# A change to a kernel

A Trainium2 kernel in Tile. Each change is traced through the code before it is run; then its result is given, and at the end why.

## The inputs

From the reference program:

~~~python
kernel_name = 'mk_decoder_postln_d2_seqx_r8_086ed8'
~~~

The reference program's inputs, by name, type and shape:

~~~text
x: float32 [32, 56, 128]
ctx_1024: float32 [32, 1500, 128]
L0_attn_wq: float32 [128, 128]
L0_attn_bq: float32 [128]
L0_attn_wk: float32 [128, 128]
L0_attn_bk: float32 [128]
L0_attn_wv: float32 [128, 128]
L0_attn_bv: float32 [128]
L0_attn_wo: float32 [128, 128]
L0_attn_bo: float32 [128]
L0_xattn_Wk: float32 [128, 128]
L0_xattn_Wv: float32 [128, 128]
L0_xattn_bv: float32 [128]
L0_xattn_Wq: float32 [128, 128]
L0_xattn_bq: float32 [128]
L0_xattn_Wo: float32 [128, 128]
L0_xattn_bo: float32 [128]
L0_ffn_w_up: float32 [8, 512, 128]
L0_ffn_w_down: float32 [8, 128, 512]
L0_ffn_b_up: float32 [8, 512]
L0_ffn_b_down: float32 [8, 128]
L0_ffn_w_router: float32 [8, 128]
L1_attn_ln_g: float32 [128]
L1_attn_ln_b: float32 [128]
L1_attn_mix_w: float32 [128, 1, 3]
L1_attn_mix_b: float32 [128]
L1_attn_Wi: float32 [128, 128]
L1_attn_bi: float32 [128]
L1_attn_Wsin: float32 [128, 32]
L1_attn_bsin: float32 [32]
L1_attn_Wd: float32 [128, 32]
L1_attn_bd: float32 [32]
L1_attn_Wsel: float32 [128, 32]
L1_attn_bsel: float32 [32]
L1_attn_Wso: float32 [32, 128]
L1_attn_bso: float32 [128]
L1_attn_Wg: float32 [128, 128]
L1_attn_bg: float32 [128]
L1_attn_Wout: float32 [128, 128]
L1_attn_bout: float32 [128]
L1_xattn_ln_gamma: float32 [128]
L1_xattn_ln_beta: float32 [128]
L1_xattn_w_q: float32 [128, 1024]
L1_xattn_w_kv: float32 [128, 2048]
L1_xattn_w_out: float32 [1024, 128]
L1_xattn_b_out: float32 [128]
L1_xattn_gate: float32 [1]
L1_ffn_shared_gate: float32 [256, 128]
L1_ffn_shared_up: float32 [256, 128]
L1_ffn_shared_down: float32 [128, 256]
L1_ffn_gate_w: float32 [8, 128, 256]
L1_ffn_up_w: float32 [8, 128, 256]
L1_ffn_down_w: float32 [8, 256, 128]
L1_ffn_router_w: float32 [8, 128]
L1_ffn_routing_bias: float32 [8]
~~~

## The kernel

This version passes the check below.

~~~python
import math
from contextlib import ExitStack
import concourse.bass as bass
import concourse.tile as tile
from concourse import mybir
from concourse.masks import make_identity
from concourse._compat import with_exitstack
F32 = mybir.dt.float32
AF = mybir.ActivationFunctionType
ALU = mybir.AluOpType
AX = mybir.AxisListType
B, S, D, SK = 32, 56, 128, 1500
G = 4
NG = B // G
T = G * S
NJ = G // 2
TP = 2 * S
H0, DH0, WIN = 16, 8, 32
H1, DH1 = 16, 64
E = 8
U0, U1 = 512, 256
SD = 32
PK, CK = 125, 12
NS, CS = 3, 4
EPS = 1e-5
NEG = -1.0e30
SQ = [
    "wq0", "wk0", "wv0", "wo0", "xq0", "xk0", "xv0", "xo0", "wi1", "wg1", "wout1",
]
C_SIN = len(SQ) * D
C_DEC = C_SIN + SD
C_SEL = C_DEC + SD
C_R0 = C_SEL + SD
C_R1 = C_R0 + E
N_SQ = C_R1 + E
VEC = [
    "bq0", "bk0", "bv0", "xbq0", "xbv0", "lng1", "lnb1", "mixb1", "mw0", "mw1", "mw2",
    "bi1", "bg1", "bso1", "xg1", "xb1",
]
C_BUP = len(VEC)
N_VEC = C_BUP + E * U0 // D
SVEC = ["bsin1", "bdec1", "bsel1"]
ROW = ["bo0", "xbo0", "bout1", "xbo1"]
C_RB = len(ROW) * D
C_GATE = C_RB + E
N_ROW = C_GATE + 1
CYCLE = 1 / 2400
MATMUL_MIN, TRANSPOSE = 0.23, 0.145
PRE_US, POST_US = 93.0, 31.0
BLOCKS = ((0, 512), (512, 384))
@with_exitstack
def decoder_kernel(
    ctx: ExitStack,
    tc: tile.TileContext,
    x: bass.AP,
    mem: bass.AP,
    sq_w: bass.AP,
    vecs: bass.AP,
    svecs: bass.AP,
    rows: bass.AP,
    wup0: bass.AP,
    wdn0: bass.AP,
    bdn0: bass.AP,
    wso1: bass.AP,
    heads1: bass.AP,
    shared1: bass.AP,
    gate1: bass.AP,
    up1: bass.AP,
    down1: bass.AP,
    out: bass.AP,
):
    nc = tc.nc
    PSUM = bass.MemoryType.PSUM
    P = 128
    NQ = H1 * S
    const = ctx.enter_context(tc.tile_pool(name="const", bufs=1))
    p_s = ctx.enter_context(tc.tile_pool(name="p_s", bufs=3, space=PSUM))
    p_v = ctx.enter_context(tc.tile_pool(name="p_v", bufs=2, space=PSUM))
    p_t = ctx.enter_context(tc.tile_pool(name="p_t", bufs=1, space=PSUM))
    p_f = ctx.enter_context(tc.tile_pool(name="p_f", bufs=2, space=PSUM))
    dram = ctx.enter_context(tc.tile_pool(name="dram", bufs=1, space=bass.MemoryType.DRAM))
    def bank(pool, tag):
        return pool.tile([P, 512], F32, tag=tag, name=tag)
    clock = {"pe": 0.0}
    def mm(ps, lhsT, rhs, start=True, stop=True):
        nc.tensor.matmul(ps, lhsT=lhsT, rhs=rhs, start=start, stop=stop)
        n = math.prod(rhs.shape[1:])
        clock["pe"] += max(4 * n * CYCLE + 0.016, MATMUL_MIN)
    def tr(ps, in_):
        k = in_.shape[0]
        nc.tensor.transpose(ps, in_, ident[:k, :k])
        clock["pe"] += TRANSPOSE
    ident = const.tile([P, P], F32, name="ident")
    make_identity(nc, ident)
    sq = const.tile([P, N_SQ], F32, name="sq")
    nc.sync.dma_start(sq[:, : 4 * D], sq_w[:, : 4 * D])
    vec = const.tile([P, N_VEC], F32, name="vec")
    nc.sync.dma_start(vec, vecs)
    row = const.tile([P, N_ROW], F32, name="row")
    nc.sync.dma_start(row, rows.to_broadcast([P, N_ROW]))
    svec = const.tile([SD, len(SVEC)], F32, name="svec")
    nc.sync.dma_start(svec, svecs)
    wso = const.tile([SD, D], F32, name="wso")
    nc.sync.dma_start(wso, wso1)
    bdn = const.tile([E, D], F32, name="bdn")
    nc.sync.dma_start(bdn, bdn0)
    w_sh = const.tile([P, 3 * U1], F32, name="w_sh")
    m1 = const.tile([P, H1, D], F32, name="m1")
    n1 = const.tile([P, H1, D], F32, name="n1")
    cxN = [const.tile([PK, CK, D + 1], F32, name=f"cxN{i}") for i in range(2)]
    amN = [const.tile([PK, CK, D + 1], F32, name=f"amN{i}") for i in range(2)]
    amT = const.tile([P, CK * PK], F32, name="amT")
    for t in (*cxN, *amN):
        nc.gpsimd.memset(t[:, :, D : D + 1], 1.0)
    memT = [dram.tile([P, CK * PK], F32, tag=f"memT{b}", name=f"memT{b}") for b in range(B)]
    qo = [const.tile([P, 2, NQ], F32, name=f"qo{i}") for i in range(3)]
    qpad = const.tile([P, G, 64], F32, name="qpad")
    nc.gpsimd.memset(qpad, 0.0)
    hp = const.tile([P, G, S + 2], F32, name="hp")
    nc.gpsimd.memset(hp, 0.0)
    def sqw(name):
        i = SQ.index(name)
        return sq[:, i * D : (i + 1) * D]
    def vcol(name):
        i = VEC.index(name)
        return vec[:, i : i + 1]
    def rowb(name):
        i = ROW.index(name)
        return row[:TP, i * D : (i + 1) * D]
    hmask = const.tile([P, H0], F32, name="hmask")
    nc.gpsimd.memset(hmask, 1.0)
    nc.gpsimd.affine_select(
        out=hmask, in_=hmask, compare_op=ALU.is_ge, fill=0.0, base=0,
        pattern=[[-DH0, H0]], channel_multiplier=1,
    )
    nc.gpsimd.affine_select(
        out=hmask, in_=hmask, compare_op=ALU.is_ge, fill=0.0, base=DH0 - 1,
        pattern=[[DH0, H0]], channel_multiplier=-1,
    )
    hmask4 = const.tile([P, 4], F32, name="hmask4")
    nc.vector.tensor_reduce(hmask4, hmask.rearrange("p (g r) -> p r g", g=4), AX.X, ALU.max)
    vmask = const.tile([P, 4, 32], F32, name="vmask")
    nc.gpsimd.memset(vmask, 1.0)
    for base, sign, op in ((0, 1, ALU.is_ge), (DH0 - 1, -1, ALU.is_ge)):
        nc.gpsimd.affine_select(
            out=vmask, in_=vmask, compare_op=op, fill=0.0, base=base,
            pattern=[[-sign * DH0, 4], [sign, 32]], channel_multiplier=0,
        )
    wmask = const.tile([TP, TP], F32, name="wmask")
    nc.gpsimd.memset(wmask, 0.0)
    for base, step, mult in ((WIN, -1, 1), (WIN, 1, -1)):
        nc.gpsimd.affine_select(
            out=wmask, in_=wmask, compare_op=ALU.is_ge, fill=NEG, base=base,
            pattern=[[step, TP]], channel_multiplier=mult,
        )
    nc.gpsimd.affine_select(
        out=wmask[:, :S], in_=wmask[:, :S], compare_op=ALU.is_ge, fill=NEG,
        base=S - 1, pattern=[[0, S]], channel_multiplier=-1,
    )
    nc.gpsimd.affine_select(
        out=wmask[:, S:], in_=wmask[:, S:], compare_op=ALU.is_ge, fill=NEG,
        base=-S, pattern=[[0, S]], channel_multiplier=1,
    )
    eid = const.tile([TP, NJ, E], F32, name="eid")
    nc.gpsimd.iota(
        eid, pattern=[[0, NJ], [1, E]], base=0, channel_multiplier=0,
        allow_small_or_imprecise_dtypes=True,
    )
    eid_far = const.tile([TP, NJ, E], F32, name="eid_far")
    nc.gpsimd.tensor_scalar(eid_far, eid, float(E), None, ALU.add)
    mhalf = const.tile([P, 1], F32, name="mhalf")
    nc.gpsimd.memset(mhalf, -0.5)
    tgate = const.tile([P, 1], F32, name="tgate")
    nc.scalar.activation(tgate, row[:, C_GATE : C_GATE + 1], AF.Tanh)
    gbias = const.tile([TP, D], F32, name="gbias")
    nc.gpsimd.tensor_scalar(gbias, rowb("xbo1"), tgate[:TP], None, ALU.mult)
    hbg = const.tile([P, 1], F32, name="hbg")
    nc.gpsimd.tensor_scalar(hbg, vcol("bg1"), 0.5, None, ALU.mult)
    hsv = const.tile([SD, len(SVEC)], F32, name="hsv")
    nc.gpsimd.tensor_scalar(hsv, svec, 0.5, None, ALU.mult)
    hwso = const.tile([SD, D], F32, name="hwso")
    nc.gpsimd.tensor_scalar(hwso, wso, 0.5, None, ALU.mult)
    def fold_heads(hw):
        for dst, a, b, sc in ((m1, 0, 1, DH1**-0.5), (n1, 2, 3, 1.0)):
            for q in range(2):
                for par in range(2):
                    ps = bank(p_f, "f")
                    r0 = par * DH1
                    for i in range(4):
                        mm(
                            ps[:, i * D : (i + 1) * D],
                            hw[r0 : r0 + DH1, a, 4 * q + i, :],
                            hw[r0 : r0 + DH1, b, 4 * q + i, :],
                        )
                    nc.vector.tensor_scalar_mul(
                        dst[:, 8 * q + par : 8 * q + 8 : 2, :],
                        ps.rearrange("p (h d) -> p h d", h=4), sc,
                    )
                    yield
    sbig = ctx.enter_context(tc.tile_pool(name="sbig", bufs=1))
    mid = ctx.enter_context(tc.tile_pool(name="mid", bufs=1))
    work = ctx.enter_context(tc.tile_pool(name="work", bufs=2))
    tiny = ctx.enter_context(tc.tile_pool(name="tiny", bufs=4))
    wst = ctx.enter_context(tc.tile_pool(name="wst", bufs=2))
    def wide_tile(tag, bufs=1):
        return work.tile([P, T], F32, tag=tag, name=tag, bufs=bufs)
    def tok_tile(tag, bufs=2):
        return work.tile([TP, D], F32, tag=tag, name=tag, bufs=bufs)
    def big_tile(i):
        return mid.tile([P, H0 * TP], F32, tag=f"big{i}", name=f"big{i}")
    def hidden_tile():
        return mid.tile([P, U0 // D, T], F32, tag="hT", name="hT", bufs=2)
    def pair(t, j):
        return t[:, j * TP : (j + 1) * TP]
    def linear(lhsT, rhs, n, m=P):
        ps = bank(p_f, "f")
        mm(ps[:m, :n], lhsT, rhs)
        return ps[:m, :n]
    def affine(out, in_, bias, scale=1.0):
        nc.scalar.activation(out, in_, AF.Identity, bias=bias, scale=scale)
    def transposed(tiles):
        ps = bank(p_f, "f")
        for j, t in enumerate(tiles):
            tr(pair(ps, j), t)
        return ps[:, :T]
    def to_features(tiles, tag):
        t = wide_tile(tag)
        nc.vector.tensor_copy(t, transposed(tiles))
        return t
    def moments(r):
        st = tiny.tile([TP, 6], F32, tag="st", name="st")
        nc.vector.bn_stats(st, r)
        mv = tiny.tile([TP, 2], F32, tag="mv", name="mv")
        nc.vector.bn_aggr(mv, st)
        return mv
    def scaled(r, mv, mul, add, tag, bufs=2):
        rs = tiny.tile([TP, 1], F32, tag="rs", name="rs")
        nc.gpsimd.tensor_scalar(rs, mv[:, 1:2], mul, add, ALU.mult, ALU.add)
        nc.gpsimd.tensor_tensor(rs, rs, mhalf[:TP], ALU.pow)
        y = tok_tile(tag, bufs)
        nc.vector.tensor_scalar(y, r, mv[:, 0:1], rs, ALU.subtract, ALU.mult)
        return y
    def normalize(r, tag, bufs=2):
        return scaled(r, moments(r), 1.0, EPS, tag, bufs)
    def normalize_twice(r, tag, bufs=2):
        mv = moments(r)
        h = scaled(r, mv, 1.0 + EPS, EPS * EPS, "h")
        return scaled(r, mv, 1.0, EPS, tag, bufs), h
    def plus(a, b, tag="r"):
        r = tok_tile(tag)
        nc.vector.tensor_tensor(r, a, b, ALU.add)
        return r
    def ahead(a, b, tag="res"):
        r = tok_tile(tag)
        nc.gpsimd.tensor_tensor(r, a, b, ALU.add)
        return r
    obias = const.tile([TP, D], F32, name="obias")
    nc.vector.tensor_tensor(
        obias, linear(vcol("bv0").to_broadcast([P, TP]), sqw("wo0"), D, TP), rowb("bo0"), ALU.add
    )
    HOP, NORM, LOAD = 2.5, 6.0, 14.0
    def self_attention(xs):
        xT = to_features(xs, "xT")
        res = [ahead(t, obias) for t in xs]
        yield HOP
        qT, kT, oT = wide_tile("qT0"), wide_tile("kT0"), wide_tile("oT0")
        affine(qT, linear(sqw("wq0"), xT, T), vcol("bq0"))
        yield 0
        affine(kT, linear(sqw("wk0"), xT, T), vcol("bk0"))
        yield 0
        vs, kbs = [], []
        for j in range(NJ):
            v = hidden_tile().rearrange("p u t -> p (u t)")[:TP, : H0 * 32]
            v = v.rearrange("p (h f) -> p h f", h=H0)
            nc.vector.tensor_tensor(
                v.rearrange("p (i r) f -> p i r f", i=4),
                linear(pair(xT, j), sqw("wv0"), D, TP)
                .rearrange("p (i f) -> p i f", i=4).unsqueeze(2).to_broadcast([TP, 4, 4, 32]),
                vmask[:TP].unsqueeze(1).to_broadcast([TP, 4, 4, 32]),
                ALU.mult,
            )
            kb = mid.tile([P, 4, TP], F32, tag="kb", name="kb", bufs=2)
            nc.gpsimd.tensor_tensor(
                kb,
                pair(kT, j).unsqueeze(1).to_broadcast([P, 4, TP]),
                hmask4.unsqueeze(2).to_broadcast([P, 4, TP]),
                ALU.mult,
            )
            vs.append(v)
            kbs.append(kb)
            yield HOP
        w = 4 * TP
        for j in range(NJ):
            s = big_tile(0)[:TP]
            s3 = s.rearrange("p (h k) -> p h k", h=H0)
            mx = tiny.tile([TP, H0], F32, tag="mx16", name="mx16")
            for i0 in (0, 2):
                pss = []
                for i in (i0, i0 + 1):
                    r = slice(32 * i, 32 * i + 32)
                    ps = bank(p_f, "f")
                    mm(ps[:TP, :w], pair(qT, j)[r], kbs[j][r].rearrange("p h k -> p (h k)"))
                    pss.append(ps)
                for i, ps in zip((i0, i0 + 1), pss):
                    c = slice(4 * i, 4 * i + 4)
                    nc.vector.scalar_tensor_tensor(
                        s3[:, c, :],
                        ps[:TP, :w].rearrange("p (h k) -> p h k", h=4),
                        DH0**-0.5,
                        wmask.unsqueeze(1).to_broadcast([TP, 4, TP]),
                        ALU.mult, ALU.add,
                    )
                    nc.vector.tensor_reduce(mx[:, c], s3[:, c, :], AX.X, ALU.max)
                    nc.gpsimd.tensor_tensor(
                        s3[:, c, :], s3[:, c, :],
                        mx[:, c].unsqueeze(2).to_broadcast([TP, 4, TP]), ALU.subtract,
                    )
                    nc.scalar.activation(
                        s[:, i * w : (i + 1) * w], s[:, i * w : (i + 1) * w], AF.Exp
                    )
                yield 0
            yield 2.5
            st = big_tile(1)[:TP]
            st3 = st.rearrange("p (h q) -> p h q", h=H0)
            for i in range(4):
                ps = bank(p_f, "f")
                for h in range(4):
                    tr(ps[:TP, h * TP : (h + 1) * TP], s3[:, 4 * i + h, :])
                nc.scalar.copy(st[:, i * w : (i + 1) * w], ps[:TP, :w])
                yield 0
            yield HOP
            pz = bank(p_f, "f")
            for r in range(4):
                for i in range(4):
                    mm(
                        pz[32 * i : 32 * i + 32, :TP], vmask[:TP, r, :], st3[:, 4 * i + r, :],
                        start=(r == 0), stop=(r == 3),
                    )
            po = bank(p_f, "f")
            for r in range(4):
                for i in range(4):
                    mm(
                        po[32 * i : 32 * i + 32, :TP], vs[j][:, 4 * i + r, :],
                        st3[:, 4 * i + r, :], start=(r == 0), stop=(r == 3),
                    )
            rz = work.tile([P, TP], F32, tag="o0", name="o0", bufs=1)
            nc.vector.reciprocal(rz, pz[:, :TP])
            nc.vector.tensor_tensor(pair(oT, j), po[:, :TP], rz, ALU.mult)
            yield HOP
        ys = []
        for j in range(NJ):
            ys.append(normalize(plus(linear(pair(oT, j), sqw("wo0"), D, TP), res[j]), "y"))
            yield 0
        yield NORM
        return ys
    def load_x0(p, g):
        for i in range(2):
            b = g * G + 2 * p + i
            nc.sync.dma_start(cxN[i][:, :, :D], mem[b].rearrange("(p c) d -> p c d", p=PK))
    def cross_attention_0(xs, g):
        xT = to_features(xs, "xT")
        res = [ahead(t, rowb("xbo0")) for t in xs]
        yield HOP
        qp, oT, vT = wide_tile("qT0"), wide_tile("oT0"), wide_tile("kT0")
        affine(qp, linear(sqw("xq0"), xT, T), vcol("xbq0"))
        yield HOP
        nc.scalar.mul(
            qpad[:, :, :S],
            linear(sqw("xk0"), qp, T).rearrange("p (b s) -> p b s", b=G),
            1.0 / math.sqrt(D),
        )
        w = CS * PK
        for p in range(NJ):
            cxT = [big_tile(i) for i in range(2)]
            for i in range(2):
                for k in range(NS):
                    ps = bank(p_f, "f")
                    for c in range(CS):
                        tr(ps[:, c * PK : (c + 1) * PK], cxN[i][:, k * CS + c, :D])
                    copy = nc.vector.tensor_copy if k == 1 else nc.scalar.copy
                    copy(cxT[i][:, k * w : (k + 1) * w], ps[:, :w])
                    yield 0
                nc.sync.dma_start(memT[g * G + 2 * p + i], cxT[i][:, : CK * PK])
            yield 0.4
            pr = cxT[0]
            mx = tiny.tile([P, NS], F32, tag="mx", name="mx")
            for k in range(NS):
                ps = bank(p_f, "f")
                for i in range(2):
                    mm(
                        ps[64 * i : 64 * i + 64, :w], qpad[:, 2 * p + i, :],
                        cxT[i][:, k * w : (k + 1) * w],
                    )
                nc.scalar.copy(pr[:, k * w : (k + 1) * w], ps[:, :w])
                nc.vector.tensor_reduce(
                    mx[:, k : k + 1], pr[:, k * w : (k + 1) * w], AX.X, ALU.max
                )
                yield 0
            nm = tiny.tile([P, 1], F32, tag="nm", name="nm")
            nc.vector.tensor_reduce(nm, mx, AX.X, ALU.max, negate=True)
            for k in range(NS):
                nc.scalar.activation(
                    pr[:, k * w : (k + 1) * w], pr[:, k * w : (k + 1) * w], AF.Exp, bias=nm
                )
            yield 5.0
            pt = cxT[1][:PK, : CK * P].rearrange("p (c q) -> p c q", c=CK)
            for k in range(NS):
                ps = bank(p_f, "f")
                for c in range(CS):
                    lo = (k * CS + c) * PK
                    tr(ps[:PK, c * P : (c + 1) * P], pr[:, lo : lo + PK])
                copy = nc.scalar.copy if k == 1 else nc.vector.tensor_copy
                copy(
                    pt[:, k * CS : (k + 1) * CS, :],
                    ps[:PK].rearrange("p (c q) -> p c q", c=CS),
                )
                yield 0
            yield 0.8
            po = bank(p_f, "f")
            for c in range(CK):
                for i in range(2):
                    mm(
                        po[64 * i : 64 * i + 64, : D + 1], pt[:, c, 64 * i : 64 * i + 64],
                        cxN[i][:, c, :], start=(c == 0), stop=(c == CK - 1),
                    )
            rz = tiny.tile([P, 1], F32, tag="rz", name="rz")
            nc.vector.reciprocal(rz, po[:, D : D + 1])
            o = work.tile([P, D], F32, tag="ao0", name="ao0")
            nc.scalar.activation(o, po[:, :D], AF.Copy, scale=rz)
            if p + 1 < NJ:
                load_x0(p + 1, g)
            elif g + 1 < NG:
                load_x0(0, g + 1)
            yield 2.5
            ps = bank(p_f, "f")
            tr(ps[:, :P], o)
            nc.vector.tensor_copy(
                pair(oT, p).rearrange("p (b s) -> p b s", b=2),
                ps[:, :P].rearrange("p (b s) -> p b s", b=2)[:, :, :S],
            )
            yield LOAD if p + 1 < NJ else HOP
        affine(vT, linear(sqw("xv0"), oT, T), vcol("xbv0"))
        yield HOP
        ys = []
        for j in range(NJ):
            ys.append(normalize(plus(linear(pair(vT, j), sqw("xo0"), D, TP), res[j]), "y"))
            yield 0
        yield NORM
        return ys
    def top2(lg):
        def col(tag):
            return tiny.tile([TP, NJ], F32, tag=tag, name=tag, bufs=2)
        def all_(tag):
            return tiny.tile([TP, NJ, E], F32, tag=tag, name=tag, bufs=2)
        def wide_of(c):
            return c.unsqueeze(2).to_broadcast([TP, NJ, E])
        picks = []
        for n in range(2):
            m = col(f"m{n}")
            nc.vector.tensor_reduce(m, lg, AX.X, ALU.max)
            eq = all_("eq")
            nc.vector.tensor_tensor(eq, lg, wide_of(m), ALU.is_equal)
            nc.vector.scalar_tensor_tensor(eq, eq, -float(E), eid_far, ALU.mult, ALU.add)
            first = col("first")
            nc.vector.tensor_reduce(first, eq, AX.X, ALU.min)
            hot = all_(f"hot{n}")
            nc.vector.tensor_tensor(hot, eid, wide_of(first), ALU.is_equal)
            if n == 0:
                rest = all_("rest")
                nc.vector.scalar_tensor_tensor(rest, hot, NEG, lg, ALU.mult, ALU.add)
                lg = rest
            picks.append((m, hot))
        return picks
    def mix(picks, weights):
        w = tiny.tile([TP, NJ, E], F32, tag="wmix", name="wmix", bufs=2)
        t = tiny.tile([TP, NJ, E], F32, tag="wtmp", name="wtmp", bufs=2)
        for dst, (_, hot), p in zip((w, t), picks, weights):
            nc.vector.tensor_tensor(dst, hot, p.unsqueeze(2).to_broadcast([TP, NJ, E]), ALU.mult)
        nc.vector.tensor_tensor(w, w, t, ALU.add)
        return w
    def router(xT, c0):
        ps = bank(p_f, "f")
        for j in range(NJ):
            mm(ps[:TP, j * E : (j + 1) * E], pair(xT, j), sq[:, c0 : c0 + E])
        return ps[:TP, : NJ * E].rearrange("p (j e) -> p j e", j=NJ)
    def down(hT, w, nu, j):
        ps = bank(p_f, "f")
        for u in range(nu):
            mm(
                ps[:TP, :D], pair(hT[:, u, :], j), w[:, u * D : (u + 1) * D],
                start=(u == 0), stop=(u == nu - 1),
            )
        return ps[:TP, :D]
    def experts_0(xs):
        nu = U0 // D
        def weights(e):
            wu = wst.tile([P, U0], F32, tag="w0", name="wu0", bufs=4)
            nc.sync.dma_start(wu, wup0[:, e * U0 : (e + 1) * U0])
            wd = wst.tile([P, U0], F32, tag="w0", name="wd0", bufs=4)
            nc.sync.dma_start(wd, wdn0[:, e * U0 : (e + 1) * U0])
            return wu, wd
        ws = weights(0)
        xT = to_features(xs, "xT")
        yield HOP
        lg = tiny.tile([TP, NJ, E], F32, tag="lg", name="lg", bufs=2)
        nc.vector.tensor_copy(lg, router(xT, C_R0))
        picks = top2(lg)
        p1 = tiny.tile([TP, NJ], F32, tag="p1", name="p1", bufs=2)
        p2 = tiny.tile([TP, NJ], F32, tag="p2", name="p2", bufs=2)
        nc.vector.tensor_tensor(p2, picks[1][0], picks[0][0], ALU.subtract)
        nc.scalar.activation(p2, p2, AF.Exp)
        nc.vector.tensor_scalar_add(p1, p2, 1.0)
        nc.vector.reciprocal(p1, p1)
        nc.vector.tensor_tensor(p2, p2, p1, ALU.mult)
        w = mix(picks, (p1, p2))
        yield 0
        acc = []
        hT = None
        for e in range(E + 1):
            last, now = (ws, hT), None
            if e < E:
                if e > 0:
                    ws = nxt
                if e + 1 < E:
                    nxt = weights(e + 1)
                hT = hidden_tile()
                for u in range(nu):
                    nc.scalar.activation(
                        hT[:, u, :], linear(ws[0][:, u * D : (u + 1) * D], xT, T), AF.Gelu,
                        bias=vec[:, C_BUP + e * nu + u : C_BUP + e * nu + u + 1],
                    )
                    yield 0
            if e == 0:
                wT = work.tile([E, T], F32, tag="wT", name="wT", bufs=1)
                ps = bank(p_f, "f")
                for j in range(NJ):
                    mm(pair(ps[:E], j), w[:, j, :], ident[:TP, :TP])
                nc.vector.tensor_copy(wT, ps[:E, :T])
                yield HOP
                for j in range(NJ):
                    acc.append(plus(linear(pair(wT, j), bdn, D, TP), xs[j], "acc"))
            else:
                for j in range(NJ):
                    nc.vector.scalar_tensor_tensor(
                        acc[j], down(last[1], last[0][1], nu, j),
                        w[:, j, e - 1 : e], acc[j], ALU.mult, ALU.add,
                    )
                    yield 0
        both = [normalize_twice(a, "y") for a in acc]
        yield NORM
        return both
    def recurrent_mixer(both):
        res, hs = [], [h for _, h in both]
        for t, _ in both:
            r = tok_tile("res")
            nc.vector.scalar_tensor_tensor(r, t, 2.0, rowb("bout1"), ALU.mult, ALU.add)
            res.append(r)
        affine(
            hp[:, :, 1 : S + 1], transposed(hs).rearrange("p (b s) -> p b s", b=G),
            vcol("lnb1"), vcol("lng1"),
        )
        mT = wide_tile("xT")
        m3 = mT.rearrange("p (b s) -> p b s", b=G)
        nc.vector.tensor_scalar(
            m3, hp[:, :, 0:S], vcol("mw0"), vcol("mixb1"), ALU.mult, ALU.add
        )
        for k in (1, 2):
            nc.vector.scalar_tensor_tensor(
                m3, hp[:, :, k : k + S], vcol(f"mw{k}"), m3, ALU.mult, ALU.add
            )
        yield 2.8
        small = big_tile(0)[:SD]
        def state_in(c0, scale, bias, i):
            t = small[:, i * T : (i + 1) * T]
            nc.scalar.activation(
                t, linear(sq[:, c0 : c0 + SD], mT, T, SD), AF.Tanh, bias=bias[:, i : i + 1],
                scale=scale,
            )
            return t
        dec = state_in(C_DEC, 0.5, hsv, 1)
        yield 0
        xst = state_in(C_SIN, 1.0, svec, 0)
        yield 0
        sel = state_in(C_SEL, 0.5, hsv, 2)
        yield 0
        u, g = wide_tile("kT0"), wide_tile("qT0")
        nc.scalar.activation(u, linear(sqw("wi1"), mT, T), AF.Tanh, bias=vcol("bi1"))
        new = small[:, 3 * T : 4 * T]
        nc.vector.tensor_scalar(new, dec, -0.5, 0.5, ALU.mult, ALU.add)
        nc.vector.tensor_tensor(new, new, xst, ALU.mult)
        nc.vector.tensor_scalar(dec, dec, 0.5, 0.5, ALU.mult, ALU.add)
        nc.vector.memset(dec.rearrange("p (b s) -> p b s", b=G)[:, :, 0:1], 0.0)
        sta = xst
        nc.vector.tensor_tensor_scan(sta, dec, new, 0.0, ALU.mult, ALU.add)
        nc.vector.scalar_tensor_tensor(sta, sel, 1.0, sta, ALU.add, ALU.mult)
        yield 0
        nc.scalar.activation(g, linear(sqw("wg1"), mT, T), AF.Tanh, bias=hbg, scale=0.5)
        yield 2.5
        z = wide_tile("oT0")
        nc.vector.scalar_tensor_tensor(
            z, linear(hwso, sta, T), vcol("bso1"), u, ALU.add, ALU.subtract
        )
        nc.vector.scalar_tensor_tensor(z, g, 1.0, z, ALU.add, ALU.mult)
        nc.vector.scalar_tensor_tensor(z, z, 0.5, u, ALU.mult, ALU.add)
        yield 2.2
        ys = []
        for j in range(NJ):
            ys.append(
                normalize_twice(plus(linear(pair(z, j), sqw("wout1"), D, TP), res[j]), "y")
            )
            yield 0
        yield NORM
        return ys
    res1 = {}
    def queries_1(both, g):
        res1[g] = [ahead(t, gbias, f"res1{g % 2}") for t, _ in both]
        hs = [h for _, h in both]
        xT = wide_tile("xT")
        affine(xT, transposed(hs), vcol("xb1"), vcol("xg1"))
        yield HOP
        while not projected(2 * g - 2):
            yield None
        for i in range(H1 // 2):
            ps = bank(p_f, "f")
            for k in range(2):
                mm(ps[:, k * T : (k + 1) * T], m1[:, 2 * i + k, :], xT)
            src = ps[:, : 2 * T].rearrange("p (h b s) -> p b h s", h=2, b=G)
            for j in range(NJ):
                dst = qo[(2 * g + j) % 3][:, :, 2 * i * S : (2 * i + 2) * S]
                copy = nc.scalar.copy if j else nc.vector.tensor_copy
                copy(
                    dst.rearrange("p b (h s) -> p b h s", h=2),
                    src[:, 2 * j : 2 * j + 2],
                )
            yield 0.5
    done = set()
    def projected(pp):
        return pp < 0 or pp in done
    def experts_1(xs):
        nu = U1 // D
        def weights(e):
            t = wst.tile([P, 3 * U1], F32, tag="w1", name="w1", bufs=3)
            for i, w in enumerate((gate1, up1, down1)):
                nc.sync.dma_start(t[:, i * U1 : (i + 1) * U1], w[:, e * U1 : (e + 1) * U1])
            return t
        xT = to_features(xs, "pxT")
        yield HOP
        lg = tiny.tile([TP, NJ, E], F32, tag="lg", name="lg", bufs=2)
        nc.vector.tensor_tensor(
            lg, router(xT, C_R1),
            row[:TP, C_RB : C_RB + E].unsqueeze(1).to_broadcast([TP, NJ, E]), ALU.add,
        )
        nc.scalar.activation(lg, lg, AF.Exp, scale=-1.0)
        nc.vector.tensor_scalar_add(lg, lg, 1.0)
        nc.vector.reciprocal(lg, lg)
        picks = top2(lg)
        p1 = tiny.tile([TP, NJ], F32, tag="p1", name="p1", bufs=2)
        p2 = tiny.tile([TP, NJ], F32, tag="p2", name="p2", bufs=2)
        nc.vector.tensor_tensor(p2, picks[0][0], picks[1][0], ALU.add)
        nc.vector.reciprocal(p2, p2)
        nc.vector.tensor_scalar_mul(p2, p2, 0.5)
        nc.vector.tensor_tensor(p1, picks[0][0], p2, ALU.mult)
        nc.vector.tensor_tensor(p2, picks[1][0], p2, ALU.mult)
        w = mix(picks, (p1, p2))
        yield 0
        acc = []
        ws, hT, nxt = w_sh, None, None
        for e in range(E + 2):
            last = (ws, hT)
            if e <= E:
                if e > 0:
                    ws = nxt
                if e < E:
                    nxt = weights(e)
                hT = mid.tile([P, nu, T], F32, tag="h1", name="h1", bufs=2)
                flat = hT.rearrange("p u t -> p (u t)")
                pg, pu = bank(p_f, "f"), bank(p_f, "f")
                for ps, lo in ((pg, 0), (pu, U1)):
                    for u in range(nu):
                        c = lo + u * D
                        mm(ps[:, u * T : (u + 1) * T], ws[:, c : c + D], xT)
                th = mid.tile([P, nu * T], F32, tag="th", name="th")
                nc.scalar.activation(th, pg[:, : nu * T], AF.Tanh, scale=0.5)
                nc.vector.scalar_tensor_tensor(
                    th, th, 1.0, pg[:, : nu * T], ALU.add, ALU.mult
                )
                nc.vector.tensor_tensor(flat, th, pu[:, : nu * T], ALU.mult)
                yield 1.2
            if e == 1:
                for j in range(NJ):
                    a = tok_tile("pacc")
                    nc.vector.scalar_tensor_tensor(
                        a, down(last[1], last[0][:, 2 * U1 :], nu, j), 0.5, xs[j],
                        ALU.mult, ALU.add,
                    )
                    acc.append(a)
                    yield 0
            elif e > 1:
                for j in range(NJ):
                    nc.vector.scalar_tensor_tensor(
                        acc[j], down(last[1], last[0][:, 2 * U1 :], nu, j),
                        w[:, j, e - 2 : e - 1], acc[j], ALU.mult, ALU.add,
                    )
                    yield 0
        return [normalize(a, "pz") for a in acc]
    def load_x(g):
        xs = []
        for j in range(NJ):
            t = tok_tile("xin", 4)
            nc.sync.dma_start(t, x[g * T + j * TP : g * T + (j + 1) * TP, :])
            xs.append(t)
        return xs
    ready = set()
    xin = {}
    def pre(g):
        xs = xin.pop(g)
        if g + 1 < NG:
            xin[g + 1] = load_x(g + 1)
        xs = yield from self_attention(xs)
        xs = yield from cross_attention_0(xs, g)
        xs = yield from experts_0(xs)
        xs = yield from recurrent_mixer(xs)
        yield from queries_1(xs, g)
        ready.add(g)
    attended = set()
    def post(g):
        xs = []
        for j in range(NJ):
            pp = 2 * g + j
            while pp not in attended:
                yield None
            yield HOP
            ps = bank(p_f, "f")
            for h in range(H1):
                mm(
                    ps[:, :TP], n1[:, h, :], qo[pp % 3][:, :, h * S : (h + 1) * S],
                    start=(h == 0), stop=(h == H1 - 1),
                )
            yT = work.tile([P, TP], F32, tag="yT", name="yT")
            nc.vector.tensor_copy(yT, ps[:, :TP])
            done.add(pp)
            yield HOP
            ps = bank(p_f, "f")
            tr(ps[:TP, :D], yT)
            r = tok_tile("pr")
            nc.vector.scalar_tensor_tensor(
                r, ps[:TP, :D], tgate[:TP], res1[g][j], ALU.mult, ALU.add
            )
            xs.append(normalize(r, "py", 4))
            yield NORM if j else 0
        ys = yield from experts_1(xs)
        for j in range(NJ):
            nc.sync.dma_start(out[g * T + j * TP : g * T + (j + 1) * TP, :], ys[j])
    def attention():
        blocks = [(b, q0, n) for b in range(B) for q0, n in BLOCKS]
        prev = None
        old = None
        tail = []
        for i in range(len(blocks) + 2):
            cur = None
            if i < len(blocks):
                b, q0, n = blocks[i]
                if q0 == 0:
                    if b % G == 0:
                        yield ("need", b // G)
                    if b == 0:
                        nc.sync.dma_start(amT, memT[0])
                        nc.sync.dma_start(
                            amN[0][:, :, :D], mem[0].rearrange("(p c) d -> p c d", p=PK)
                        )
                s = sbig.tile([P, CK, n], F32, tag=f"s{n}", name=f"s{n}")[:PK]
                m = mid.tile([PK, 2, 512], F32, tag="m", name="m")[:, :, :n]
                qT = qo[(b // 2) % 3][:, b % 2, q0 : q0 + n]
                cur = (b, q0, n, s)
                for c in range(CK):
                    ps = bank(p_s, "s")
                    mm(ps[:PK, :n], amT[:, c * PK : (c + 1) * PK], qT)
                    nc.scalar.copy(s[:, c, :], ps[:PK, :n])
                    if c % 2 == 1 and c > 1:
                        a = s[:, 0:2, :] if c == 3 else m
                        nc.vector.tensor_tensor(m, a, s[:, c - 1 : c + 1, :], ALU.max)
                    if c % 2 == 0 and tail:
                        tail.pop(0)()
                    if c == 9 and old is not None:
                        outputs(old)
                        old = None
                    if c % 2:
                        yield 0
                nc.vector.tensor_tensor(m[:, 0, :], m[:, 0, :], m[:, 1, :], ALU.max)
                if q0 and b + 1 < B:
                    nc.sync.dma_start(amT, memT[b + 1])
            elif old is not None:
                outputs(old)
                old = None
            for f in tail:
                f()
            tail = []
            os = []
            nt = prev[2] // P if prev else 0
            for t in range(max(nt, 2)):
                if t < nt:
                    po = values(prev, t)
                    for k in range(3):
                        next(po)
                        if t == 1 and k == 1 and cur:
                            nb = spread(cur, nm)
                            tail = probabilities(cur, nb)
                            for f in tail[:1]:
                                f()
                            tail = tail[1:]
                        yield 0
                    os.append(next(po))
                elif t == 1 and cur:
                    yield 1.0
                    nb = spread(cur, nm)
                    tail = probabilities(cur, nb)
                if t == 0 and cur:
                    if not nt:
                        yield 1.0
                    nm = maxima(cur, m)
                if t >= 2 and tail:
                    tail.pop(0)()
            if prev:
                old = (prev, os)
            if cur and cur[1] == 0 and cur[0] + 1 < B:
                nc.sync.dma_start(
                    amN[(cur[0] + 1) % 2][:, :, :D],
                    mem[cur[0] + 1].rearrange("(p c) d -> p c d", p=PK),
                )
            prev = cur
    def maxima(blk, m):
        nt = blk[2] // P
        ps = bank(p_t, "t")
        for t in range(nt):
            tr(ps[:, t * PK : (t + 1) * PK], m[:, 0, t * P : (t + 1) * P])
        nm = tiny.tile([P, 4], F32, tag="nm1", name="nm1", bufs=2)
        nc.vector.tensor_reduce(
            nm[:, :nt], ps[:, : nt * PK].rearrange("p (t k) -> p t k", t=nt), AX.X, ALU.max,
            negate=True,
        )
        return nm
    def spread(blk, nm):
        n = blk[2]
        ps = bank(p_t, "t")
        for t in range(n // P):
            mm(ps[:PK, t * P : (t + 1) * P], nm[:, t : t + 1].to_broadcast([P, PK]), ident)
        nb = mid.tile([PK, 512], F32, tag="nb", name="nb")[:, :n]
        nc.scalar.copy(nb, ps[:PK, :n])
        return nb
    def probabilities(blk, nb):
        _, _, n, s = blk
        def part(k):
            c = s[:, 3 * k : 3 * k + 3, :]
            nc.vector.tensor_tensor(
                c, c, nb.unsqueeze(1).to_broadcast([PK, 3, n]), ALU.add
            )
            nc.scalar.activation(c, c, AF.Exp)
        return [lambda k=k: part(k) for k in range(4)]
    def values(blk, t):
        b, _, _, s = blk
        po = bank(p_v, "v")
        for c in range(CK):
            mm(
                po[:, : D + 1], s[:, c, t * P : (t + 1) * P], amN[b % 2][:, c, :],
                start=(c == 0), stop=(c == CK - 1),
            )
            if c % 4 == 3:
                yield
        rz = tiny.tile([P, 1], F32, tag="rz1", name="rz1")
        nc.vector.reciprocal(rz, po[:, D : D + 1])
        o = work.tile([P, D], F32, tag="ao", name="ao", bufs=5)
        nc.scalar.activation(o, po[:, :D], AF.Copy, scale=rz)
        yield o
    def outputs(old):
        (b, q0, n, _), os = old
        ps = bank(p_t, "t")
        for t, o in enumerate(os):
            tr(ps[:, t * P : (t + 1) * P], o)
        nc.vector.tensor_copy(qo[(b // 2) % 3][:, b % 2, q0 : q0 + n], ps[:, :n])
        if q0 and b % 2:
            attended.add(b // 2)
    class Thread:
        def __init__(self, gen):
            self.gen, self.spent, self.at, self.over = gen, 0.0, 0.0, False
        def step(self):
            t0 = clock["pe"]
            try:
                lat = next(self.gen)
            except StopIteration:
                lat, self.over = 0, True
            self.spent += clock["pe"] - t0
            self.at = clock["pe"] + (lat or 0)
            return lat is not None
        def drain(self, *others):
            while not self.over:
                if not self.step():
                    for o in others:
                        if not o.over:
                            o.step()
    hw = sbig.tile([P, CK, 512], F32, tag="s512", name="s512")
    hw = hw.rearrange("p c n -> p (c n)")[:, : 4 * H1 // 2 * D]
    hw = hw.rearrange("p (a i d) -> p a i d", a=4, i=H1 // 2)
    xin[0] = load_x(0)
    load_x0(0, 0)
    for lo, hi in ((4 * D, 8 * D), (8 * D, N_SQ)):
        nc.sync.dma_start(sq[:, lo:hi], sq_w[:, lo:hi])
    nc.gpsimd.dma_start(hw, heads1)
    nc.gpsimd.dma_start(w_sh, shared1)
    pres = [Thread(pre(g)) for g in range(NG)]
    posts = [Thread(post(g)) for g in range(NG)]
    folds = Thread(fold_heads(hw))
    while not pres[0].over:
        pres[0].step()
        if not folds.over:
            folds.step()
    folds.drain()
    main = Thread(attention())
    group, began = -1, 0.0
    share = 165.0
    while not main.over:
        t0 = main.spent
        got = None
        c0 = clock["pe"]
        try:
            got = next(main.gen)
        except StopIteration:
            main.over = True
        main.spent += clock["pe"] - c0
        if isinstance(got, tuple):
            group = got[1]
            began = main.spent
            pres[group].drain(*posts)
            continue
        p = (main.spent - began) / share
        work_ = []
        if group + 1 < NG:
            work_.append((pres[group + 1], PRE_US, p / 0.94))
        for k in range(max(0, group - 1), group + 1):
            work_.append((posts[k], POST_US, p / 0.85 if k < group else -1.0))
        if group >= 0:
            work_.append((posts[group], 4.0, p))
        for th, total, due in work_:
            while not th.over and th.at <= clock["pe"] and th.spent < total * max(due, 0.0):
                if not th.step():
                    break
    for th in posts:
        th.drain()
def _packed(i):
    import numpy as np
    a = {k: np.asarray(v) for k, v in i.items()}
    f = np.float32
    def units(w):
        e, u, d = w.shape
        return w.reshape(e, u // D, D, d).transpose(2, 0, 1, 3).reshape(D, -1)
    def heads(w):
        return w.reshape(H1 // 2, 2 * DH1, D).transpose(1, 0, 2)
    sq = [
        a["L0_attn_wq"].T, a["L0_attn_wk"].T, a["L0_attn_wv"].T, a["L0_attn_wo"].T,
        a["L0_xattn_Wq"].T, a["L0_xattn_Wk"], a["L0_xattn_Wv"].T, a["L0_xattn_Wo"].T,
        a["L1_attn_Wi"], a["L1_attn_Wg"], a["L1_attn_Wout"],
        a["L1_attn_Wsin"], a["L1_attn_Wd"], a["L1_attn_Wsel"],
        a["L0_ffn_w_router"].T, a["L1_ffn_router_w"].T,
    ]
    mw = a["L1_attn_mix_w"]
    vec = [
        a["L0_attn_bq"], a["L0_attn_bk"], a["L0_attn_bv"], a["L0_xattn_bq"], a["L0_xattn_bv"],
        a["L1_attn_ln_g"], a["L1_attn_ln_b"], a["L1_attn_mix_b"],
        mw[:, 0, 0], mw[:, 0, 1], mw[:, 0, 2],
        a["L1_attn_bi"], a["L1_attn_bg"], a["L1_attn_bso"],
        a["L1_xattn_ln_gamma"], a["L1_xattn_ln_beta"],
    ]
    row = [
        a["L0_attn_bo"], a["L0_xattn_bo"], a["L1_attn_bout"], a["L1_xattn_b_out"],
        a["L1_ffn_routing_bias"], a["L1_xattn_gate"],
    ]
    kvT = a["L1_xattn_w_kv"].T
    inner = H1 * DH1
    packed = {
        "x": a["x"].reshape(B * S, D),
        "mem": a["ctx_1024"],
        "sq_w": np.concatenate(sq, 1),
        "vecs": np.concatenate(
            [np.stack(vec, 1), a["L0_ffn_b_up"].reshape(E * U0 // D, D).T], 1
        ),
        "svecs": np.stack([a["L1_attn_bsin"], a["L1_attn_bd"], a["L1_attn_bsel"]], 1),
        "rows": np.concatenate(row)[None, :],
        "wup0": a["L0_ffn_w_up"].transpose(2, 0, 1).reshape(D, -1),
        "wdn0": units(a["L0_ffn_w_down"].transpose(0, 2, 1)),
        "bdn0": a["L0_ffn_b_down"],
        "wso1": a["L1_attn_Wso"],
        "heads1": np.stack(
            [
                heads(a["L1_xattn_w_q"].T), heads(kvT[:inner]), heads(kvT[inner:]),
                heads(a["L1_xattn_w_out"]),
            ],
            1,
        ),
        "shared1": np.concatenate(
            [
                a["L1_ffn_shared_gate"].T, a["L1_ffn_shared_up"].T,
                units(a["L1_ffn_shared_down"].T[None]),
            ],
            1,
        ),
        "gate1": a["L1_ffn_gate_w"].transpose(1, 0, 2).reshape(D, -1),
        "up1": a["L1_ffn_up_w"].transpose(1, 0, 2).reshape(D, -1),
        "down1": units(a["L1_ffn_down_w"]),
    }
    for k, v in packed.items():
        assert v.dtype == f, k
    return {k: np.ascontiguousarray(v) for k, v in packed.items()}
def kernel(**inputs):
    import concourse.bacc as _bacc
    from concourse.bass_utils import run_bass_kernel_spmd as _run
    nc = _bacc.Bacc("TRN2", target_bir_lowering=False, num_devices=1)
    arrays, args = {}, []
    for name, a in _packed(inputs).items():
        arrays[f"in_{name}_dram"] = a
        args.append(nc.dram_tensor(f"in_{name}_dram", a.shape, F32, kind="ExternalInput").ap())
    args.append(nc.dram_tensor("out_0_dram", (B * S, D), F32, kind="ExternalOutput").ap())
    with tile.TileContext(nc) as tc:
        decoder_kernel(tc, *args)
    r = _run(nc, [arrays], core_ids=[0])
    return r.results[0]["out_0_dram"].reshape(B, S, D)
~~~

## The check

Each version is built for the chip and then run in the instruction-level simulator with its race detector on. The run must end, and the outputs must be finite and agree with the reference within bounds. A version can fail by a data race, a semaphore race, a deadlock, NaN or inf, wrong values, a read of memory that it has not written, or a refusal by the build. The simulator fills memory that was never written with NaN and refuses most reads of bytes that still belong to an earlier tile. Tile gives a tile its slot at its first write; tiles of one tag take their slots in the order in which the code first writes them, while other ready work may be reordered; a deadlock over slots is found when the kernel is built. The race detector takes semaphore waits and drains, with what follows from them, as order. Queue order serves between TensorE's matmuls and transposes, except in the row-tile case below; on another engine it does not order a compute instruction's write after an earlier compute instruction's read, whatever the distance. It also counts as data races, when nothing orders them, two engines on one PSUM bank and 32-partition quadrant, reads included; two matmuls from different row tiles of one tiling mode into one bank and quadrant; and two Pool instructions in which different Q7 cores both read or both write the same 16 partitions, the cores being counted from each operand's start partition. A wait on an engine's compute instruction covers its earlier compute instructions. Most reads of SBUF or PSUM bytes last written under another tensor's name are refused, padding included.

## Change 1, to the kernel above

~~~diff
--- before.py
+++ after.py
@@ -46,7 +46,7 @@
 N_ROW = C_GATE + 1
 CYCLE = 1 / 2400
 MATMUL_MIN, TRANSPOSE = 0.23, 0.145
-PRE_US, POST_US = 93.0, 31.0
+PRE_US, POST_US = 74.0, 31.0
 BLOCKS = ((0, 512), (512, 384))
 @with_exitstack
 def decoder_kernel(
@@ -85,7 +85,9 @@
     def mm(ps, lhsT, rhs, start=True, stop=True):
         nc.tensor.matmul(ps, lhsT=lhsT, rhs=rhs, start=start, stop=stop)
         n = math.prod(rhs.shape[1:])
-        clock["pe"] += max(4 * n * CYCLE + 0.016, MATMUL_MIN)
+        k, m = lhsT.shape[0], math.prod(lhsT.shape[1:])
+        part = 0.5 if k <= 32 else 0.25 if m <= 32 else 0.5 if m <= 64 else 1.0
+        clock["pe"] += part * max(4 * n * CYCLE + 0.016, MATMUL_MIN)
     def tr(ps, in_):
         k = in_.shape[0]
         nc.tensor.transpose(ps, in_, ident[:k, :k])
@@ -222,9 +224,9 @@
         ps = bank(p_f, "f")
         for j, t in enumerate(tiles):
             tr(pair(ps, j), t)
-        return ps[:, :T]
+        return ps[:, : len(tiles) * TP]
     def to_features(tiles, tag):
-        t = wide_tile(tag)
+        t = wide_tile(tag)[:, : len(tiles) * TP]
         nc.vector.tensor_copy(t, transposed(tiles))
         return t
     def moments(r):
@@ -448,23 +450,24 @@
         yield NORM
         return ys
     def top2(lg):
+        nj = lg.shape[1]
         def col(tag):
-            return tiny.tile([TP, NJ], F32, tag=tag, name=tag, bufs=2)
+            return tiny.tile([TP, nj], F32, tag=tag, name=tag, bufs=2)
         def all_(tag):
-            return tiny.tile([TP, NJ, E], F32, tag=tag, name=tag, bufs=2)
+            return tiny.tile([TP, nj, E], F32, tag=tag, name=tag, bufs=2)
         def wide_of(c):
-            return c.unsqueeze(2).to_broadcast([TP, NJ, E])
+            return c.unsqueeze(2).to_broadcast([TP, nj, E])
         picks = []
         for n in range(2):
             m = col(f"m{n}")
             nc.vector.tensor_reduce(m, lg, AX.X, ALU.max)
             eq = all_("eq")
             nc.vector.tensor_tensor(eq, lg, wide_of(m), ALU.is_equal)
-            nc.vector.scalar_tensor_tensor(eq, eq, -float(E), eid_far, ALU.mult, ALU.add)
+            nc.vector.scalar_tensor_tensor(eq, eq, -float(E), eid_far[:, :nj], ALU.mult, ALU.add)
             first = col("first")
             nc.vector.tensor_reduce(first, eq, AX.X, ALU.min)
             hot = all_(f"hot{n}")
-            nc.vector.tensor_tensor(hot, eid, wide_of(first), ALU.is_equal)
+            nc.vector.tensor_tensor(hot, eid[:, :nj], wide_of(first), ALU.is_equal)
             if n == 0:
                 rest = all_("rest")
                 nc.vector.scalar_tensor_tensor(rest, hot, NEG, lg, ALU.mult, ALU.add)
@@ -472,17 +475,18 @@
             picks.append((m, hot))
         return picks
     def mix(picks, weights):
-        w = tiny.tile([TP, NJ, E], F32, tag="wmix", name="wmix", bufs=2)
-        t = tiny.tile([TP, NJ, E], F32, tag="wtmp", name="wtmp", bufs=2)
+        nj = weights[0].shape[1]
+        w = tiny.tile([TP, nj, E], F32, tag="wmix", name="wmix", bufs=2)
+        t = tiny.tile([TP, nj, E], F32, tag="wtmp", name="wtmp", bufs=2)
         for dst, (_, hot), p in zip((w, t), picks, weights):
-            nc.vector.tensor_tensor(dst, hot, p.unsqueeze(2).to_broadcast([TP, NJ, E]), ALU.mult)
+            nc.vector.tensor_tensor(dst, hot, p.unsqueeze(2).to_broadcast([TP, nj, E]), ALU.mult)
         nc.vector.tensor_tensor(w, w, t, ALU.add)
         return w
-    def router(xT, c0):
+    def router(xT, c0, nj=NJ):
         ps = bank(p_f, "f")
-        for j in range(NJ):
+        for j in range(nj):
             mm(ps[:TP, j * E : (j + 1) * E], pair(xT, j), sq[:, c0 : c0 + E])
-        return ps[:TP, : NJ * E].rearrange("p (j e) -> p j e", j=NJ)
+        return ps[:TP, : nj * E].rearrange("p (j e) -> p j e", j=nj)
     def down(hT, w, nu, j):
         ps = bank(p_f, "f")
         for u in range(nu):
@@ -637,7 +641,8 @@
     def projected(pp):
         return pp < 0 or pp in done
     def experts_1(xs):
-        nu = U1 // D
+        nu, nj = U1 // D, len(xs)
+        n = nj * TP
         def weights(e):
             t = wst.tile([P, 3 * U1], F32, tag="w1", name="w1", bufs=3)
             for i, w in enumerate((gate1, up1, down1)):
@@ -645,17 +650,17 @@
             return t
         xT = to_features(xs, "pxT")
         yield HOP
-        lg = tiny.tile([TP, NJ, E], F32, tag="lg", name="lg", bufs=2)
+        lg = tiny.tile([TP, nj, E], F32, tag="lg", name="lg", bufs=2)
         nc.vector.tensor_tensor(
-            lg, router(xT, C_R1),
-            row[:TP, C_RB : C_RB + E].unsqueeze(1).to_broadcast([TP, NJ, E]), ALU.add,
+            lg, router(xT, C_R1, nj),
+            row[:TP, C_RB : C_RB + E].unsqueeze(1).to_broadcast([TP, nj, E]), ALU.add,
         )
         nc.scalar.activation(lg, lg, AF.Exp, scale=-1.0)
         nc.vector.tensor_scalar_add(lg, lg, 1.0)
         nc.vector.reciprocal(lg, lg)
         picks = top2(lg)
-        p1 = tiny.tile([TP, NJ], F32, tag="p1", name="p1", bufs=2)
-        p2 = tiny.tile([TP, NJ], F32, tag="p2", name="p2", bufs=2)
+        p1 = tiny.tile([TP, nj], F32, tag="p1", name="p1", bufs=2)
+        p2 = tiny.tile([TP, nj], F32, tag="p2", name="p2", bufs=2)
         nc.vector.tensor_tensor(p2, picks[0][0], picks[1][0], ALU.add)
         nc.vector.reciprocal(p2, p2)
         nc.vector.tensor_scalar_mul(p2, p2, 0.5)
@@ -672,22 +677,24 @@
                     ws = nxt
                 if e < E:
                     nxt = weights(e)
-                hT = mid.tile([P, nu, T], F32, tag="h1", name="h1", bufs=2)
-                flat = hT.rearrange("p u t -> p (u t)")
+                hT = mid.tile([P, nu, T], F32, tag="h1", name="h1", bufs=2)[:, :, :n]
                 pg, pu = bank(p_f, "f"), bank(p_f, "f")
                 for ps, lo in ((pg, 0), (pu, U1)):
                     for u in range(nu):
                         c = lo + u * D
-                        mm(ps[:, u * T : (u + 1) * T], ws[:, c : c + D], xT)
-                th = mid.tile([P, nu * T], F32, tag="th", name="th")
-                nc.scalar.activation(th, pg[:, : nu * T], AF.Tanh, scale=0.5)
+                        mm(ps[:, u * n : (u + 1) * n], ws[:, c : c + D], xT)
+                th = mid.tile([P, nu * T], F32, tag="th", name="th")[:, : nu * n]
+                nc.scalar.activation(th, pg[:, : nu * n], AF.Tanh, scale=0.5)
                 nc.vector.scalar_tensor_tensor(
-                    th, th, 1.0, pg[:, : nu * T], ALU.add, ALU.mult
+                    th, th, 1.0, pg[:, : nu * n], ALU.add, ALU.mult
                 )
-                nc.vector.tensor_tensor(flat, th, pu[:, : nu * T], ALU.mult)
+                nc.vector.tensor_tensor(
+                    hT, th.rearrange("p (u t) -> p u t", u=nu),
+                    pu[:, : nu * n].rearrange("p (u t) -> p u t", u=nu), ALU.mult,
+                )
                 yield 1.2
             if e == 1:
-                for j in range(NJ):
+                for j in range(nj):
                     a = tok_tile("pacc")
                     nc.vector.scalar_tensor_tensor(
                         a, down(last[1], last[0][:, 2 * U1 :], nu, j), 0.5, xs[j],
@@ -696,7 +703,7 @@
                     acc.append(a)
                     yield 0
             elif e > 1:
-                for j in range(NJ):
+                for j in range(nj):
                     nc.vector.scalar_tensor_tensor(
                         acc[j], down(last[1], last[0][:, 2 * U1 :], nu, j),
                         w[:, j, e - 2 : e - 1], acc[j], ALU.mult, ALU.add,
@@ -724,7 +731,7 @@
         ready.add(g)
     attended = set()
     def post(g):
-        xs = []
+        xs, t0 = [], g * T
         for j in range(NJ):
             pp = 2 * g + j
             while pp not in attended:
@@ -747,10 +754,13 @@
                 r, ps[:TP, :D], tgate[:TP], res1[g][j], ALU.mult, ALU.add
             )
             xs.append(normalize(r, "py", 4))
-            yield NORM if j else 0
-        ys = yield from experts_1(xs)
-        for j in range(NJ):
-            nc.sync.dma_start(out[g * T + j * TP : g * T + (j + 1) * TP, :], ys[j])
+            if j + 1 < NJ and g + 1 < NG:
+                continue
+            yield NORM
+            for y in (yield from experts_1(xs)):
+                nc.sync.dma_start(out[t0 : t0 + TP, :], y)
+                t0 += TP
+            xs = []
     def attention():
         blocks = [(b, q0, n) for b in range(B) for q0, n in BLOCKS]
         prev = None
@@ -939,6 +949,8 @@
             work_.append((posts[k], POST_US, p / 0.85 if k < group else -1.0))
         if group >= 0:
             work_.append((posts[group], 4.0, p))
+        if group == NG - 1 and posts[group - 1].over:
+            work_.append((posts[group], 22.0, (p - 0.55) / 0.4))
         for th, total, due in work_:
             while not th.over and th.at <= clock["pe"] and th.spent < total * max(due, 0.0):
                 if not th.step():
~~~

### Trace

1. Hunks in order.
 - `PRE_US` goes from 93.0 to 74.0: a Python pacing constant.
 - `mm` scales `clock["pe"]` by `part`: emission order only.
 - `transposed` and `to_features` slice to `len(tiles) * TP`: tags `f`, `xT`, `pxT`.
 - `top2`, `mix` and `router` take `nj`: `tiny` tags of `bufs=2`, plus slices of `eid` and `eid_far`.
 - `experts_1` takes `nj` and `n`: tags `lg`, `p1`, `p2`, `h1`, `th`, two `f` banks.
 - `post` runs `experts_1` per pair in the last group and counts rows with `t0`.
 - The driver gets an extra entry for `posts[group]` with 22.0 when `group == NG - 1`.

2. Clock arithmetic. `lhsT.shape[0]` and `shape[1:]` exist for slices, broadcasts and tiles alike (`in_.shape` is already read from tiles in `tr`). In attention, lhsT is `amT` [128,125], `s` [125,128] or `nm` broadcast [128,125], so `part` is 1. One b costs about: 512 block 12×0.869 + 48×0.231 + 2.1 = 23.6; 384 block 12×0.656 + 36×0.231 + 1.6 = 17.8. Four b give 165, matching `share = 165.0`. So p still runs 0 to 1 per group.

3. Pre cost. Halved or quartered items: self scores (k=32) 6.1 to 3.05, `pz`/`po` (m=32) 14.7 to 3.7, cross scores (m=64) 13.6 to 6.8, cross `po` 11.1 to 5.5, and small ones. The total falls from about 103 to about 75. With due p/0.94 the limit reaches 74×1.06 = 78, so pre finishes near p=0.95, or `pres[group].drain(*posts)` completes it.

4. Does pacing break a Python-order dependence? `nc.sync.dma_start(amT, memT[b + 1])` for b=4g+3 is emitted before the "need" of group g+1. The writer is `nc.sync.dma_start(memT[g * G + 2 * p + i], ...)` in pair 0 of pre(g+1), reached at roughly 20 to 25 of 75 units. At the read p is near 1, so the limit is far above that. The latency gates (`HOP`, `LOAD`) sum to tens of units against a clock span above 165. memT[4g+5] and later are read after the drain. The write is traced first, so this closes.

5. Does pre overrun `qo`? pre(g+1) writes slots (2g+2)%3 and (2g+3)%3, the latter being 2g%3. `while not projected(2 * g - 2)` covers slot 2g. Slot 2g+2 equals 2g-1, read by post(g-1) at j=1. That is emitted once pair 2g-1 is attended, at p about 0.17, whereas `projected(2g)` needs attention's pair 2g complete, p above 0.5. Pair 2g+1, being attended, sits in the third slot. `res1{g % 2}` for g+1 is taken near pre spent 68, p about 0.86, long after post(g-1) read its pair. Both close.

6. Post for g<7. At j=0 `done.add(pp)` happens, `normalize(r, "py", 4)` is appended, then `continue`. The next trip meets `while pp not in attended: yield None`, which ends the step as a break; formerly a `yield 0` preceded it. At j=1, `xs` holds two tiles, then `yield NORM` and `experts_1`. Rows: t0=g*224, then +112. Same rows as before.

7. Post for g=7. j=0: `j + 1 < NJ` holds but `g + 1 < NG` is 8<8, false, so `experts_1([y0])` runs, stores rows 1568..1679, and t0=1680. `xs = []`. j=1 waits for 15 in `attended`. `outputs` of block 63 runs at i=65 (`elif old is not None`), adding 31//2=15 before main ends. The closing `th.drain()` therefore cannot spin. Rows 1680..1791 follow. All rows are covered once.

8. Could post(7)'s first `experts_1` interleave with post(6)'s, both using `pxT` with one slot? That would put a `pxT` copy ahead of reads of the earlier one and pin an `f` bank. The 22.0 entry demands `posts[group - 1].over`. The 4.0 entry allows a step only while spent < 4p. post(7) after its j=0 projection and transpose has 16×0.23 + 0.145 = 3.825, so it may enter only for p>0.956. Post(6) totals 2×3.825 + 0.75 + 9×(1.557+0.92) = 30.7, below 31, with its limit full at p=0.85. Its latency yields add about 9×1.2 plus a few HOPs, small beside 165. Its wait for 13 ends early in group 7. So it is over before 0.956. The post costs use m=112 or 128, so `part` leaves them untouched.

9. During `pres[7].drain(*posts)`, others step only when pre yields None. post(7) there yields None, since 14 is not in `attended`. Closed.

10. Shapes with nj=1, n=112. `xT` is [128,112]; `transposed` writes ps[:, :112], all of what is copied. `router` writes columns 0:8 and reads [112,1,8]. `tensor_reduce` gives [112,1]; `unsqueeze(2)` broadcasts to [112,1,8]. `eid[:, :1]` matches. pg and pu are written at 0:112 and 112:224, read `: nu * n` = 224. Both fit a 2 KiB bank.

11. `th` slice [:, :224] splits to [128,2,112]; `pu` likewise; `hT` is [:, :, :112] of a [128,2,224] tile. Is an unwritten column read? `down` takes `pair(hT[:, u, :], 0)`, columns 0:112 of each u, all written. Element count 224 on each side. One input is in PSUM and one in SBUF; the Trainium skill's PSUM page permits VectorE at most one tensor input from PSUM, so it is legal. Writes to `th` and its read are both on tile-tracked data. With nj=2, n=224 and hT covers the whole tile as before.

12. Slot use. Tile size for a tag is its maximum, so smaller tiles fit and space does not grow (`h1` and `th` keep their size). `wmix`, two slots: in group 7 no pre is live, leaving post(6) then post(7) twice in sequence. `py`, four slots: two of post(6), one plus one of post(7). `pacc` and `pz` two slots: one each trip, released by the DMA store. `w1` with three slots: each call of `experts_1` consumes its own loads in order; `w_sh` is constant.

13. No `f` bank is held across a yield in the changed code: pg and pu are both consumed before `yield 1.2`, and `down` is consumed before `yield 0`. With one `experts_1` call live at a time, a reorder of threads is not likely to strand the two banks. Row-tile use is unchanged.

14. Numerics: one-tile expert passes compute the same per-token sums; the router weights w[:, 0, e-2] belong to the tile in `xs[0]`. No value change.

15. Weighing. No fault is certain. The riskiest access is the second use of `pxT` by post(7) next to post(6); it is closed by `posts[group - 1].over` and the 4.0 bound. Next is the early `memT[b + 1]` read, closed by pre's progress. The forecast is that the version passes.

Verdict before the run: it passes the check (chance of passing: 90 in 100).

### Result

The version passed the check.

## Why change 1 passed

A near version deadlocked:

~~~text
DeadlockException: Deadlock detected!
Tile w1_18322 (needed by I-18323, InstDMACopy from kernel.py::649) is waiting for a slot of tag 'w1' (without tag= or offset=, a tile's tag is its name) of pool 'wst' (bufs=3); all of that tag's slots are held by w1_18010, w1_18107, w1_18291.
Tile h1_18295 (needed by I-18305, InstTensorTensor from kernel.py::691) is waiting for a slot of tag 'h1' (without tag= or offset=, a tile's tag is its name) of pool 'mid' (bufs=2); all of that tag's slots are held by h1_18111, h1_18241.
[cut]
~~~

From that version to this one:

~~~diff
--- before.py
+++ after.py
@@ -950,5 +950,5 @@
         if group >= 0:
             work_.append((posts[group], 4.0, p))
-        if group == NG - 1:
+        if group == NG - 1 and posts[group - 1].over:
             work_.append((posts[group], 22.0, (p - 0.55) / 0.4))
         for th, total, due in work_:
~~~

The weak place is two live `experts_1` calls. Each keeps `last` for `down`, the current `ws` and `nxt`, so in mid-loop one call already needs all three `w1` slots, and its `hT` pair needs both `h1` slots. This change lets `post(7)` enter `experts_1` after its first pair, with a 22.0 budget from p = 0.55.

Without `posts[group - 1].over`, the 22.0 entry covers the 3.825 of projection work of `post(7)` from p about 0.62, and pair 14 is attended at p about 0.67, so `post(7)` can go on to `experts_1` soon after that. At 0.67 `post(6)` is allowed 31 × 0.67 / 0.85 = 24.4 of its 30.7; it can finish only near p = 0.84. The calls therefore interleave. The near version's message fits this: `w1_18322` waits on three held `w1` tiles, `h1_18295` on two held `h1` tiles. Which call owns each tile is not named; likely both calls do. Tiles of one tag are first written in code order, so a slot whose releasing `down` comes later in the code than the waiting write closes a cycle when that `down` itself depends on a tile queued behind the waiting write and no other slot of the tag can come free.

With the condition, the second call is traced after the first is over. The remaining 4.0 entry admits `post(7)` only above p = 0.956. The deciding rule is Tile's slot rule, stated with the check; the message confirms it. No program was built from the near version, so nothing reaches a chip.

The trace in hindsight. Step 8 decided it: it asked whether `post(6)` and `post(7)` interleave and closed on `posts[group - 1].over`. It named only `pxT` and an `f` bank; the message names `w1` and `h1`. Step 12 closed `w1` for each call by itself and gave only the size of `h1`.

Step 3, "cross scores (m=64) 13.6 to 6.8": 2 × 3 × 2 = 12 matmuls of 0.849 give 10.2, halved 5.1. Step 3, "from about 103 to about 75": the sum is about 100 to about 73.5.

Step 4, "20 to 25 of 75 units": the first `memT` write comes near 16.

Step 12, "released by the DMA store": true of `pz`; `pacc` is last read by `normalize`.

None of these alters the outcome. The pass settles the pacing doubts of steps 4 and 5 for the build and simulator; a chip run is not run.

To carry over. When a change lets a generator that holds several slots of a tag across yields start earlier, count the slots two live calls need and find the condition that keeps the first call over before the second enters.
